# A change to a kernel

A Trainium2 kernel in Tile for eight cores. Each change is traced through the code before it is run; then its result is given, and at the end why.

## The reference

~~~python
import numpy as np
import jax
import jax.numpy as jnp
def _softmax(x, axis=-1):
    return jax.nn.softmax(x, axis=axis)
def _gelu(x):
    return jax.nn.gelu(x, approximate=True)
def _silu(x):
    return jax.nn.silu(x)
def _sigmoid(x):
    return jax.nn.sigmoid(x)
def _layernorm(x, axis=-1, eps=1e-05):
    m = jnp.mean(x, axis=axis, keepdims=True)
    v = jnp.var(x, axis=axis, keepdims=True)
    return (x - m) / jnp.sqrt(v + eps)
def _scatter_add(tgt, idx, src, axis=0):
    return tgt.at[idx].add(src)
def _segment_sum(src, seg, n):
    return jax.ops.segment_sum(src, seg, n)
kernel_name = 'mk_xattn_ffn_d1_seqx_r4_e438a9'
def setup_float32(seed: int=0):
    np.random.seed(seed)
    _w = jnp.asarray
    def _rec_inputs():
        import jax
        import jax.numpy as jnp
        _rk = jax.random.key(0)
        x = -1.394e-06 + 0.9999 * jax.random.normal(jax.random.fold_in(_rk, 1), (8, 512, 256), jnp.float32)
        _lenS = 512 - jax.random.randint(jax.random.fold_in(_rk, 7), (8,), 0, max(1, 512 // 4) + 1, jnp.int32)
        _lenS2 = 512 - jax.random.randint(jax.random.fold_in(_rk, 8), (8,), 0, max(1, 512 // 4) + 1, jnp.int32)
        _ctx_1024P = jax.random.normal(jax.random.fold_in(_rk, 11), (8, 16, 256), jnp.float32)
        _ctx_1024c = jax.random.dirichlet(jax.random.fold_in(_rk, 511), 0.3 * jnp.ones((16,), jnp.float32), (8, 512))
        _ctx_1024t = jnp.einsum('bsk,bkd->bsd', _ctx_1024c, _ctx_1024P)
        _ctx_1024t = _ctx_1024t * jax.lax.rsqrt(jnp.mean(jnp.square(_ctx_1024t)) + 1e-12) * 0.953939
        ctx_1024 = -0.000292821 + 1.00034 * (_ctx_1024t + 0.3 * jax.random.normal(jax.random.fold_in(_rk, 611), (8, 512, 256), jnp.float32))
        return (x, ctx_1024)
    x, ctx_1024 = _rec_inputs()
    def _L0_xattn_setup():
        import jax, jax.numpy as jnp
        import numpy as np
        NUM_HEADS = 16
        D_MODEL = 256
        LN_EPS = 1e-05
        key = jax.random.key(0)
        ks = jax.random.split(key, 10)
        B, S, D = (2, 512, D_MODEL)
        s = 1.0 / np.sqrt(D)
        return {'encoded': jax.random.normal(ks[0], (B, S, D), jnp.float32), 'decoded': jax.random.normal(ks[1], (B, S, D), jnp.float32), 'Wq': jax.random.normal(ks[2], (D, D), jnp.float32) * s, 'bq': jax.random.normal(ks[3], (D,), jnp.float32) * s, 'Wk': jax.random.normal(ks[4], (D, D), jnp.float32) * s, 'bk': jax.random.normal(ks[5], (D,), jnp.float32) * s, 'Wv': jax.random.normal(ks[6], (D, D), jnp.float32) * s, 'bv': jax.random.normal(ks[7], (D,), jnp.float32) * s, 'gamma': jnp.ones((D,), jnp.float32), 'beta': jnp.zeros((D,), jnp.float32)}
    _L0_xattn_all = _L0_xattn_setup()
    _L0_xattn_in = {k: v for k, v in _L0_xattn_all.items() if k in ('Wq', 'bq', 'Wk', 'bk', 'Wv', 'bv', 'gamma', 'beta')}
    del _L0_xattn_all
    def _L0_ffn_setup():
        import jax, jax.numpy as jnp
        import numpy as np
        B, S, H, E = (2, 2048, 256, 8)
        SCALE = 0.5
        key = jax.random.key(0)
        k1, k2 = jax.random.split(key)
        x = jax.random.normal(k1, (B, S, H), dtype=jnp.float32)
        gate_w = jax.random.normal(k2, (E, H), dtype=jnp.float32) * 0.02
        coeff = SCALE * (1.0 + 0.05 * jnp.arange(E, dtype=jnp.float32))
        expert_w = coeff[:, None, None] * jnp.eye(H, dtype=jnp.float32)
        return {'x': x, 'gate_w': gate_w, 'expert_w': expert_w}
    _L0_ffn_all = _L0_ffn_setup()
    _L0_ffn_in = {k: v for k, v in _L0_ffn_all.items() if k in ('gate_w', 'expert_w')}
    del _L0_ffn_all
    return {'x': x, 'ctx_1024': ctx_1024, 'L0_xattn_Wq': _L0_xattn_in['Wq'], 'L0_xattn_bq': _L0_xattn_in['bq'], 'L0_xattn_Wk': _L0_xattn_in['Wk'], 'L0_xattn_bk': _L0_xattn_in['bk'], 'L0_xattn_Wv': _L0_xattn_in['Wv'], 'L0_xattn_bv': _L0_xattn_in['bv'], 'L0_xattn_gamma': _L0_xattn_in['gamma'], 'L0_xattn_beta': _L0_xattn_in['beta'], 'L0_ffn_gate_w': _L0_ffn_in['gate_w'], 'L0_ffn_expert_w': _L0_ffn_in['expert_w']}
def reference_float32(x, ctx_1024, L0_xattn_Wq, L0_xattn_bq, L0_xattn_Wk, L0_xattn_bk, L0_xattn_Wv, L0_xattn_bv, L0_xattn_gamma, L0_xattn_beta, L0_ffn_gate_w, L0_ffn_expert_w):
    import jax
    import jax.numpy as jnp
    def _L0_xattn_ref(encoded, decoded, Wq, bq, Wk, bk, Wv, bv, gamma, beta):
        import jax, jax.numpy as jnp
        import numpy as np
        NUM_HEADS = 16
        D_MODEL = 256
        LN_EPS = 1e-05
        B, Sq, D = decoded.shape
        H = NUM_HEADS
        dh = D // H
        q = decoded @ Wq.T + bq
        k = encoded @ Wk.T + bk
        v = encoded @ Wv.T + bv
        q = q.reshape(B, Sq, H, dh).transpose(0, 2, 1, 3)
        k = k.reshape(B, -1, H, dh).transpose(0, 2, 1, 3)
        v = v.reshape(B, -1, H, dh).transpose(0, 2, 1, 3)
        qk = jnp.einsum('bhqd,bhkd->bhqk', q, k)
        qk = jnp.where(jnp.isnan(qk), -jnp.inf, qk)
        attn = jax.nn.softmax(qk, axis=-1)
        attn = jnp.where(jnp.isnan(attn), 0.0, attn)
        v = jnp.where(jnp.isnan(v), 0.0, v)
        z = jnp.einsum('bhqk,bhkd->bhqd', attn, v)
        z = z.reshape(B, Sq, D)
        x = z + decoded
        mu = jnp.mean(x, axis=-1, keepdims=True)
        var = jnp.var(x, axis=-1, keepdims=True)
        return (x - mu) * jax.lax.rsqrt(var + LN_EPS) * gamma + beta
    def _L0_ffn_ref(x, gate_w, expert_w):
        import jax, jax.numpy as jnp
        import numpy as np
        B, S, H, E = (2, 2048, 256, 8)
        SCALE = 0.5
        scores = jnp.einsum('bsh,eh->bse', x, gate_w)
        chosen = jnp.argmax(scores, axis=-1)
        onehot = jax.nn.one_hot(chosen, gate_w.shape[0], dtype=x.dtype)
        expert_out = jnp.einsum('bsh,efh->bsef', x, expert_w)
        return x + jnp.einsum('bsef,bse->bsf', expert_out, onehot)
    x = x + _L0_xattn_ref(ctx_1024, _layernorm(x, axis=-1), L0_xattn_Wq, L0_xattn_bq, L0_xattn_Wk, L0_xattn_bk, L0_xattn_Wv, L0_xattn_bv, L0_xattn_gamma, L0_xattn_beta)
    x = x + _L0_ffn_ref(_layernorm(x, axis=-1), L0_ffn_gate_w, L0_ffn_expert_w)
    return x
_drawn_inputs = setup_float32
def setup_float32(seed=0):
    import zlib
    import numpy as np
    out = dict(_drawn_inputs(seed))
    spreads = {'L0_xattn_gamma': (1.0, 0.2), 'L0_xattn_beta': (0.0, 0.1)}
    factors = {}
    for name, (base, spread) in spreads.items():
        noise = np.random.default_rng([zlib.crc32(name.encode()), seed]).standard_normal(out[name].shape)
        drawn = base * np.exp(spread * noise) if base else spread * noise
        out[name] = jnp.asarray(drawn.astype(out[name].dtype))
    for name, factor in factors.items():
        out[name] = (out[name] * factor).astype(out[name].dtype)
    return out
def setup_inputs():
    return {k: jnp.asarray(v).astype(jnp.bfloat16) for k, v in setup_float32(0).items()}
def reference(**inputs):
    out = reference_float32(**{k: v.astype(jnp.float32) for k, v in inputs.items()})
    return jax.tree.map(lambda v: v.astype(jnp.bfloat16), out)
~~~

## The kernel

This version passes the check below.

~~~python
from concourse import mybir
BF = mybir.dt.bfloat16
F32 = mybir.dt.float32
I32 = mybir.dt.int32
U32 = mybir.dt.uint32
ALU = mybir.AluOpType
AF = mybir.ActivationFunctionType
def input_shard_spec():
    sp = (("core_a", "core_b", "hbm"), None, None)
    return {"x": sp, "ctx_1024": sp}
def kernel(tc, ins, outs):
    nc = tc.nc
    with (
        tc.sbuf_pool(name="const", bufs=1) as cp,
        tc.sbuf_pool(name="work", bufs=2) as wp,
        tc.sbuf_pool(name="ptile", bufs=8) as pp,
        tc.psum_pool(name="spsum", bufs=2) as sp,
        tc.psum_pool(name="apsum", bufs=1) as ap_,
        tc.psum_pool(name="xpsum", bufs=1) as xp,
        tc.psum_pool(name="mpsum", bufs=2) as mp,
        tc.manual_schedule(),
    ):
        _body(tc, nc, ins, outs[0], cp, wp, pp, sp, ap_, xp, mp)
def _body(tc, nc, ins, out, cp, wp, pp, sp, ap_, xp, mp):
    x, ctx = ins["x"], ins["ctx_1024"]
    x_sb = cp.tile([128, 4, 256], BF, name="x_sb")
    ctxT = cp.tile([128, 2, 512], BF, name="ctxT")
    wkT = cp.tile([128, 2, 256], BF, name="wkT")
    wqT = cp.tile([128, 2, 256], BF, name="wqT")
    wvT = cp.tile([128, 2, 256], BF, name="wvT")
    weT = cp.tile([128, 2, 2048], BF, name="weT")
    rows = cp.tile([1, 3, 256], BF, name="rows")
    gb = cp.tile([128, 2, 256], BF, name="gb")
    gw = cp.tile([8, 256], BF, name="gw")
    xr = x[0].rearrange("(c p) f -> p c f", p=128)
    nc.sync.dma_start(out=x_sb[:, 0, :], in_=xr[:, 0, :])
    nc.scalar.dma_start(out=x_sb[:, 1, :], in_=xr[:, 1, :])
    nc.sync.dma_start_transpose(out=ctxT[:], in_=ctx[0])
    nc.sync.dma_start_transpose(out=wkT[:], in_=ins["L0_xattn_Wk"][:, :])
    nc.sync.dma_start_transpose(out=wqT[:], in_=ins["L0_xattn_Wq"][:, :])
    nc.sync.dma_start_transpose(out=wvT[:], in_=ins["L0_xattn_Wv"][:, :])
    nc.sync.dma_start_transpose(out=weT[:], in_=ins["L0_ffn_expert_w"][:, :, :].rearrange("e f h -> (e f) h"))
    onesm = cp.tile([128, 512], BF, name="onesm")
    ident = cp.tile([128, 128], BF, name="ident")
    negI = cp.tile([128, 128], BF, name="negI")
    iota8 = cp.tile([128, 8], F32, name="iota8")
    iotai = cp.tile([128, 9], I32, name="iotai")
    pbit = cp.tile([128, 1], I32, name="pbit")
    mask = cp.tile([128, 2], F32, name="mask")
    V = cp.tile([128, 4, 16, 32], BF, name="V")
    xb = cp.tile([128, 4, 256], BF, name="xb")
    st1 = cp.tile([128, 4, 6], F32, name="st1")
    mv1 = cp.tile([128, 4, 2], F32, name="mv1")
    rs1 = cp.tile([128, 4], F32, name="rs1")
    xn = cp.tile([128, 4, 256], BF, name="xn")
    KT = cp.tile([128, 2, 512], BF, name="KT")
    QT = cp.tile([128, 2, 2, 512], BF, name="QT")
    xnT = cp.tile([128, 2, 512], BF, name="xnT")
    gT = cp.tile([128, 2, 8], BF, name="gT")
    warm = cp.tile([1, 1], F32, name="warm")
    mhalf = cp.tile([128, 4], F32, name="mhalf")
    nc.vector.memset(onesm[:], 1.0)
    nc.vector.memset(mhalf[:], -0.5)
    nc.scalar.activation(out=warm[:], in_=onesm[0:1, 0:1], func=AF.Exp)
    nc.gpsimd.iota(iotai[:, 8:9], [[0, 1]], base=0, channel_multiplier=1)
    nc.gpsimd.dma_start(out=rows[:, 0, :], in_=ins["L0_xattn_bk"][:].unsqueeze(0))
    nc.gpsimd.affine_select(out=ident[:], in_=onesm[:, 0:128], compare_op=ALU.is_equal, fill=0.0, base=0, pattern=[[-1, 128]], channel_multiplier=1)
    nc.gpsimd.dma_start(out=rows[:, 1, :], in_=ins["L0_xattn_bq"][:].unsqueeze(0))
    nc.gpsimd.dma_start(out=x_sb[:, 2:4, :], in_=xr[:, 2:4, :])
    nc.vector.tensor_scalar(out=pbit[:], in0=iotai[:, 8:9], scalar1=16, scalar2=None, op0=ALU.bitwise_and)
    nc.vector.memset(V[:].rearrange("p a b c -> p (a b c)").bitcast(U32), 0)
    nc.vector.tensor_scalar(out=mask[:, 1:2], in0=pbit[:], scalar1=1.0 / 16.0, scalar2=None, op0=ALU.mult)
    nc.vector.tensor_scalar(out=mask[:, 0:1], in0=pbit[:], scalar1=-1.0 / 16.0, scalar2=1.0, op0=ALU.mult, op1=ALU.add)
    def rstd(dst, var):
        nc.vector.tensor_scalar_add(dst, var, 1e-5)
        nc.gpsimd.tensor_tensor(out=dst, in0=dst, in1=mhalf[:, 0 : dst.shape[1]], op=ALU.pow)
    def ln1a(cs):
        for c in cs:
            nc.vector.bn_stats(st1[:, c, :], x_sb[:, c, :])
        for c in cs:
            nc.vector.bn_aggr(mv1[:, c, :], st1[:, c, :])
        lo, hi = cs[0], cs[-1] + 1
        rstd(rs1[:, lo:hi], mv1[:, lo:hi, 1])
    def ln1b(c):
        nc.vector.tensor_scalar(out=xn[:, c, :], in0=x_sb[:, c, :], scalar1=mv1[:, c, 0:1], scalar2=rs1[:, c : c + 1], op0=ALU.subtract, op1=ALU.mult)
    def dummy(k, n=512):
        ps = sp.tile([128, 1024], F32, name="S")
        for _ in range(k):
            nc.tensor.matmul(ps[:, 0:n], lhsT=onesm[:, 0:128], rhs=onesm[:, 0:n], start=True, stop=True, skip_group_check=True)
    def gates():
        gps = mp.tile([128, 512], F32, name="m")
        for b in range(2):
            nc.tensor.matmul(gps[:, b * 8 : b * 8 + 8], lhsT=gw[:, b * 128 : (b + 1) * 128], rhs=ident[0:8, 0:8], start=True, stop=True, skip_group_check=True)
        nc.vector.tensor_copy(gT[:], gps[:, 0:16].rearrange("p (b e) -> p b e", b=2))
    def proj_bias(ps, i, b, n):
        nc.tensor.matmul(ps[:, 0:n], lhsT=rows[:, i, b * 128 : (b + 1) * 128], rhs=onesm[0:1, 0:n], start=True, stop=False)
    def kproj(ps, b, k0, kn, eng):
        for kb in range(2):
            nc.tensor.matmul(ps[:, 0:kn], lhsT=wkT[:, kb, b * 128 : (b + 1) * 128], rhs=ctxT[:, kb, k0 : k0 + kn], start=False, stop=kb == 1)
        if eng == "act":
            nc.scalar.activation(out=KT[:, b, k0 : k0 + kn], in_=ps[:, 0:kn], func=AF.Copy)
        else:
            nc.vector.tensor_copy(KT[:, b, k0 : k0 + kn], ps[:, 0:kn])
    def xtr(cs):
        n = len(cs) * 128
        ps = xp.tile([128, 2, 256], BF, name="x")
        for i, c in enumerate(cs):
            for kb in range(2):
                nc.tensor.transpose(ps[:, kb, i * 128 : (i + 1) * 128], xn[:, c, kb * 128 : (kb + 1) * 128], ident[:])
        nc.vector.tensor_copy(xnT[:, :, cs[0] * 128 : (cs[-1] + 1) * 128], ps[:, :, 0:n])
    def qproj(ps, b, q0, qn, eng="dve"):
        for kb in range(2):
            nc.tensor.matmul(ps[:, 0:qn], lhsT=wqT[:, kb, b * 128 : (b + 1) * 128], rhs=xnT[:, kb, q0 : q0 + qn], start=False, stop=kb == 1)
        for par in range(2):
            if eng == "both" and par == 0:
                nc.scalar.activation(out=QT[:, b, par, q0 : q0 + qn], in_=ps[:, 0:qn], func=AF.Copy, scale=mask[:, par : par + 1])
            else:
                nc.vector.tensor_scalar(out=QT[:, b, par, q0 : q0 + qn], in0=ps[:, 0:qn], scalar1=mask[:, par : par + 1], scalar2=None, op0=ALU.mult)
    def vproj(kc):
        ps = mp.tile([128, 512], F32, name="m")
        for kb in range(2):
            nc.tensor.matmul(ps[:, 0:256], lhsT=ctxT[:, kb, kc * 128 : (kc + 1) * 128], rhs=wvT[:, kb, :], start=kb == 0, stop=False)
        nc.tensor.matmul(ps[:, 0:256], lhsT=onesm[0:1, 0:128], rhs=rows[:, 2, :], start=False, stop=True)
        nc.vector.tensor_copy(V[:, kc, :, 0:16], ps[:, 0:256].rearrange("p (h d) -> p h d", h=16))
    tiles = [(0, (2 * kp, 2 * kp + 1), qq) for qq in range(4) for kp in range(2)]
    tiles += [(c, (kc,), qh) for c in range(1, 4) for qh in range(2) for kc in range(4)]
    def rhs_cols(t, src):
        c, kcs, qq = t
        if c == 0:
            return src[:, qq * 128 : (qq + 1) * 128]
        return src.rearrange("p (r q) -> p q r", q=16)[:, 8 * qq : 8 * qq + 8, :]
    def qk(t):
        c, kcs, qq = t
        b = c // 2
        S = sp.tile([128, 1024], F32, name="S")
        w = 512 // len(kcs) // 2
        for kk, kc in enumerate(kcs):
            for par in range(2):
                for gi in range(2):
                    g = 2 * (c % 2) + gi
                    o = gi * 512 + (kk * 2 + par) * w
                    dst = S[:, o : o + w]
                    if c:
                        dst = dst.rearrange("p (q r) -> p q r", r=32)
                    nc.tensor.matmul(
                        dst,
                        lhsT=KT[32 * g : 32 * g + 32, b, kc * 128 : (kc + 1) * 128],
                        rhs=rhs_cols(t, QT[32 * g : 32 * g + 32, b, par, :]),
                        start=True, stop=True, skip_group_check=True,
                        tile_position=(32 * g, 0),
                    )
        return S
    def ex(S):
        P = pp.tile([128, 1024], BF, name="P")
        nc.scalar.activation(out=P[:], in_=S[:], func=AF.Exp)
        return P
    def pv(acc, P, t):
        c, kcs, qq = t
        w = 512 // len(kcs) // 2
        for kk, kc in enumerate(kcs):
            for hl in range(4):
                gi, par = hl // 2, hl % 2
                o = gi * 512 + (kk * 2 + par) * w
                nc.tensor.matmul(acc[32 * hl : 32 * hl + 32, qq * w : (qq + 1) * w], lhsT=V[:, kc, 4 * c + hl, :], rhs=P[:, o : o + w], start=kc == 0, stop=kc == 3, tile_position=(0, 32 * hl), skip_group_check=True)
    ctxs = {}
    def zpart(c, acc, h):
        if c not in ctxs:
            ctxs[c] = dict(
                zt=wp.tile([128, 16, 32], F32, name="zt"),
                rec=wp.tile([128, 16], F32, name="rec"),
                y=wp.tile([128, 256], BF, name="y"),
                s1=wp.tile([128, 12], F32, name="s1"),
            )
        d = ctxs[c]
        zt, rec, y, s1 = d["zt"], d["rec"], d["y"], d["s1"]
        q = slice(8 * h, 8 * h + 8)
        f = slice(128 * h, 128 * h + 128)
        if c == 0:
            if h == 0:
                nc.vector.transpose(zt[:], acc[:].rearrange("p (r q) -> p q r", q=16))
        else:
            nc.vector.transpose(zt[:, q, :], acc[:, 256 * h : 256 * h + 256].rearrange("p (q r) -> p q r", r=32))
        nc.vector.reciprocal(rec[:, q], zt[:, q, 16])
        eng = nc.vector if c == 3 else nc.gpsimd
        eng.tensor_tensor(out=zt[:, q, 0:16], in0=zt[:, q, 0:16], in1=rec[:, q].unsqueeze(2).to_broadcast([128, 8, 16]), op=ALU.mult)
        eng.tensor_tensor(out=y[:, f].rearrange("p (q d) -> p q d", d=16), in0=zt[:, q, 0:16], in1=xn[:, c, f].rearrange("p (q d) -> p q d", d=16), op=ALU.add)
    def post(c):
        last = c == 3
        d = ctxs[c]
        y, s1 = d["y"], d["s1"]
        m1 = wp.tile([128, 2], F32, name="m1")
        r1 = wp.tile([128, 1], F32, name="r1")
        for h in range(2):
            nc.vector.bn_stats(s1[:, 6 * h : 6 * h + 6], y[:, 128 * h : 128 * h + 128])
        nc.vector.bn_aggr(m1[:], s1[:])
        rstd(r1[:], m1[:, 1:2])
        t = wp.tile([128, 256], F32, name="t")
        nc.vector.scalar_tensor_tensor(out=t[:], in0=y[:], scalar=m1[:, 0:1], in1=gb[:, 0, :], op0=ALU.subtract, op1=ALU.mult)
        yield
        x2 = wp.tile([128, 256], BF, name="x2")
        sm = wp.tile([128, 1], BF, name="sm")
        with nc.allow_low_precision(reason="row sum feeds a bf16 matmul operand"):
            nc.vector.scalar_tensor_tensor(out=x2[:], in0=t[:], scalar=r1[:], in1=xb[:, c, :], op0=ALU.mult, op1=ALU.add, accum_out=sm[:])
        ps = mp.tile([128, 512], F32, name="m")
        for kb in range(2):
            sl = ps[:, kb * 128 : (kb + 1) * 128]
            nc.tensor.matmul(sl, lhsT=x2[:, kb * 128 : (kb + 1) * 128], rhs=ident[:], start=True, stop=False, skip_group_check=True)
            nc.tensor.matmul(sl, lhsT=sm[:].to_broadcast([128, 128]), rhs=negI[:], start=False, stop=True, skip_group_check=True)
        if not last:
            yield
        x2T = wp.tile([128, 2, 128], BF, name="x2T")
        nc.vector.tensor_copy(x2T[:], ps[:, 0:256].rearrange("p (k q) -> p k q", k=2))
        gps = mp.tile([128, 512], F32, name="m")
        for kb in range(2):
            nc.tensor.matmul(gps[:, 0:8], lhsT=x2T[:, kb, :], rhs=gT[:, kb, :], start=kb == 0, stop=kb == 1)
        s2 = wp.tile([128, 6], F32, name="s2")
        m2 = wp.tile([128, 2], F32, name="m2")
        r2 = wp.tile([128, 1], F32, name="r2")
        nc.vector.bn_stats(s2[:], x2[:])
        nc.vector.bn_aggr(m2[:], s2[:])
        rstd(r2[:], m2[:, 1:2])
        if not last:
            yield
        sc = wp.tile([128, 8], F32, name="sc")
        mx = wp.tile([128, 8], F32, name="mx")
        ix = wp.tile([128, 8], U32, name="ix")
        oh = wp.tile([128, 8], F32, name="oh")
        nc.vector.tensor_copy(sc[:], gps[:, 0:8])
        nc.vector.max(mx[:], sc[:])
        nc.vector.max_index(ix[:], mx[:], sc[:])
        nc.vector.tensor_scalar(out=oh[:], in0=iota8[:], scalar1=ix[:, 0:1], scalar2=None, op0=ALU.is_equal)
        sel = xp.tile([128, 512], F32, name="x")
        nc.tensor.matmul(sel[:, 0:256], lhsT=ident[:], rhs=x2[:], start=True, stop=False)
        accq = []
        def accumulate(stop):
            tmp = accq.pop(0)
            for i in range(2):
                nc.tensor.matmul(sel[:, 0:256], lhsT=ident[:], rhs=tmp[:, i, :], start=False, stop=stop and i == 1)
        for n in range(4):
            if last:
                big = sp.tile([128, 1024], F32, name="S") if n % 2 == 0 else big
                eps_ = big[:, (n % 2) * 512 : (n % 2) * 512 + 512]
            else:
                eps_ = mp.tile([128, 512], F32, name="m")[:]
            for kb in range(2):
                nc.tensor.matmul(eps_, lhsT=x2T[:, kb, :], rhs=weT[:, kb, n * 512 : (n + 1) * 512], start=kb == 0, stop=kb == 1)
            tmp = wp.tile([128, 2, 256], BF, name="tmp%d" % n)
            if last and n % 2 == 1:
                for i in range(2):
                    e = 2 * n + i
                    nc.scalar.activation(out=tmp[:, i, :], in_=eps_[:, i * 256 : (i + 1) * 256], func=AF.Copy, scale=oh[:, e : e + 1])
            else:
                nc.vector.tensor_tensor(out=tmp[:], in0=eps_.rearrange("p (e f) -> p e f", e=2), in1=oh[:, 2 * n : 2 * n + 2].unsqueeze(2).to_broadcast([128, 2, 256]), op=ALU.mult)
            accq.append(tmp)
            if not last:
                if n > 0:
                    accumulate(False)
                yield
        while accq:
            accumulate(len(accq) == 1)
        mr = wp.tile([128, 1], F32, name="mr")
        xq = wp.tile([128, 256], BF, name="xq")
        nc.vector.tensor_tensor(out=mr[:], in0=m2[:, 0:1], in1=r2[:], op=ALU.mult)
        nc.vector.tensor_scalar(out=xq[:], in0=x2[:], scalar1=mr[:], scalar2=None, op0=ALU.subtract)
        if not last:
            yield
        o = wp.tile([128, 256], BF, name="o")
        nc.vector.scalar_tensor_tensor(out=o[:], in0=sel[:, 0:256], scalar=r2[:], in1=xq[:], op0=ALU.mult, op1=ALU.add)
        every = wp.tile([128, 8, 256], BF, name="every")
        with tc.collective(replica_groups=[list(range(8))], shared_outs=[every[:]], sems=1) as cc:
            (recv,) = cc.sems
            cc.remote_dma_broadcast_einops(every[:], o[:], remote_sem=recv, repeat="R p f -> S p R f")
            cc.wait_inc(recv, 16, acquire=[every[:]])
        nc.sync.dma_start(out=out[:, c * 128 : (c + 1) * 128, :].rearrange("r p f -> p r f"), in_=every[:])
    dummy(7)
    ln1a([0])
    kps = mp.tile([128, 512], F32, name="m")
    proj_bias(kps, 0, 0, 256)
    qps = mp.tile([128, 512], F32, name="m")
    proj_bias(qps, 1, 0, 128)
    ln1a([1])
    ln1b(0)
    xtr([0])
    ln1b(1)
    kproj(kps, 0, 0, 256, "act")
    qproj(qps, 0, 0, 128, "both")
    kps = mp.tile([128, 512], F32, name="m")
    proj_bias(kps, 0, 0, 256)
    kproj(kps, 0, 256, 256, "dve")
    S = [qk(tiles[0])]
    nc.gpsimd.dma_start(out=rows[:, 2, :], in_=ins["L0_xattn_bv"][:].unsqueeze(0))
    xtr([1])
    S.append(qk(tiles[1]))
    ln1a([2, 3])
    qps = mp.tile([128, 512], F32, name="m")
    proj_bias(qps, 1, 0, 128)
    qproj(qps, 0, 128, 128)
    nc.gpsimd.dma_start(out=gb[:, 0, :], in_=ins["L0_xattn_gamma"][:].unsqueeze(0).to_broadcast([128, 256]))
    nc.gpsimd.dma_start(out=gb[:, 1, :], in_=ins["L0_xattn_beta"][:].unsqueeze(0).to_broadcast([128, 256]))
    nc.gpsimd.dma_start(out=gw[:], in_=ins["L0_ffn_gate_w"][:, :])
    nc.gpsimd.iota(iotai[:, 0:8], [[1, 8]], base=0, channel_multiplier=0)
    def early():
        ln1b(2)
        ln1b(3)
        vproj(0)
        yield
        xtr([2, 3])
        vproj(1)
        ps = mp.tile([128, 512], F32, name="m")
        proj_bias(ps, 1, 0, 256)
        qproj(ps, 0, 256, 256)
        yield
        nc.vector.memset(V[:, :, :, 16:17], 1.0)
        vproj(2)
        vproj(3)
        yield
        for c in range(4):
            nc.gpsimd.tensor_tensor(out=xb[:, c, :], in0=x_sb[:, c, :], in1=gb[:, 1, :], op=ALU.add)
        nc.vector.tensor_copy(iota8[:], iotai[:, 0:8])
        nc.vector.tensor_scalar(out=negI[:], in0=ident[:], scalar1=-1.0 / 256.0, scalar2=None, op0=ALU.mult)
        yield
        gates()
        yield
        ps = mp.tile([128, 512], F32, name="m")
        proj_bias(ps, 0, 1, 512)
        kproj(ps, 1, 0, 512, "dve")
        yield
        ps = mp.tile([128, 512], F32, name="m")
        proj_bias(ps, 1, 1, 512)
        qproj(ps, 1, 0, 512)
    fillers = [early()]
    def step():
        for g in list(fillers):
            try:
                next(g)
                break
            except StopIteration:
                fillers.remove(g)
    accs = {}
    pend = []
    def drain_pv():
        P, t = pend.pop(0)
        c, kcs, qq = t
        if c not in accs:
            accs[c] = ap_.tile([128, 512], F32, name="acc")
        pv(accs[c], P, t)
        if kcs[-1] == 3:
            if c == 0 and qq == 3:
                zpart(c, accs[c], 0)
                zpart(c, accs[c], 1)
                fillers.append(post(c))
            elif c > 0:
                zpart(c, accs[c], qq)
                if qq == 1:
                    fillers.append(post(c))
    N = len(tiles)
    for n in range(N):
        P = ex(S[n])
        if n == 0:
            step()
        if n + 2 < N:
            S.append(qk(tiles[n + 2]))
        if n >= 4 and n % 2 == 0:
            while pend:
                drain_pv()
        pend.append((P, tiles[n]))
        if n:
            step()
    while pend:
        drain_pv()
    for g in fillers:
        for _ in g:
            pass
~~~

## The check

Each version is built for the chip and then run in the instruction-level simulator with its race detector on. The run must end, and the outputs must be finite and agree with the reference within bounds. A version can fail by a data race, a semaphore race, a deadlock, NaN or inf, wrong values, a read of memory that it has not written, or a refusal by the build. The simulator fills memory that was never written with NaN and refuses most reads of bytes that still belong to an earlier tile. Tile gives a tile its slot at its first write; tiles of one tag take their slots in the order in which the code first writes them, while other ready work may be reordered; a deadlock over slots is found when the kernel is built. The race detector takes semaphore waits and drains, with what follows from them, as order. Queue order serves between TensorE's matmuls and transposes, except in the row-tile case below; on another engine it does not order a compute instruction's write after an earlier compute instruction's read, whatever the distance. It also counts as data races, when nothing orders them, two engines on one PSUM bank and 32-partition quadrant, reads included; two matmuls from different row tiles of one tiling mode into one bank and quadrant; and two Pool instructions in which different Q7 cores both read or both write the same 16 partitions, the cores being counted from each operand's start partition. A wait on an engine's compute instruction covers its earlier compute instructions. Most reads of SBUF or PSUM bytes last written under another tensor's name are refused, padding included.

## Change 1, to the kernel above

~~~diff
--- before.py
+++ after.py
@@ -5,6 +5,7 @@
 U32 = mybir.dt.uint32
 ALU = mybir.AluOpType
 AF = mybir.ActivationFunctionType
+ET = mybir.EngineType
 def input_shard_spec():
     sp = (("core_a", "core_b", "hbm"), None, None)
     return {"x": sp, "ctx_1024": sp}
@@ -14,14 +15,13 @@
         tc.sbuf_pool(name="const", bufs=1) as cp,
         tc.sbuf_pool(name="work", bufs=2) as wp,
         tc.sbuf_pool(name="ptile", bufs=8) as pp,
-        tc.psum_pool(name="spsum", bufs=2) as sp,
+        tc.psum_pool(name="spsum", bufs=3) as sp,
         tc.psum_pool(name="apsum", bufs=1) as ap_,
-        tc.psum_pool(name="xpsum", bufs=1) as xp,
-        tc.psum_pool(name="mpsum", bufs=2) as mp,
-        tc.manual_schedule(),
+        tc.psum_pool(name="mpsum", bufs=1) as mp,
+        tc.manual_schedule(engines={ET.Pool, ET.Activation, ET.SP}),
     ):
-        _body(tc, nc, ins, outs[0], cp, wp, pp, sp, ap_, xp, mp)
-def _body(tc, nc, ins, out, cp, wp, pp, sp, ap_, xp, mp):
+        _body(tc, nc, ins, outs[0], cp, wp, pp, sp, ap_, mp)
+def _body(tc, nc, ins, out, cp, wp, pp, sp, ap_, mp):
     x, ctx = ins["x"], ins["ctx_1024"]
     x_sb = cp.tile([128, 4, 256], BF, name="x_sb")
     ctxT = cp.tile([128, 2, 512], BF, name="ctxT")
@@ -29,7 +29,10 @@
     wqT = cp.tile([128, 2, 256], BF, name="wqT")
     wvT = cp.tile([128, 2, 256], BF, name="wvT")
     weT = cp.tile([128, 2, 2048], BF, name="weT")
-    rows = cp.tile([1, 3, 256], BF, name="rows")
+    rows = cp.tile([1, 2, 16, 2, 16], BF, name="rows")
+    rowv = cp.tile([1, 256], BF, name="rowv")
+    wkD = cp.tile([128, 2, 16, 2, 16], BF, name="wkD")
+    wqD = cp.tile([128, 2, 16, 2, 16], BF, name="wqD")
     gb = cp.tile([128, 2, 256], BF, name="gb")
     gw = cp.tile([8, 256], BF, name="gw")
     xr = x[0].rearrange("(c p) f -> p c f", p=128)
@@ -44,33 +47,28 @@
     ident = cp.tile([128, 128], BF, name="ident")
     negI = cp.tile([128, 128], BF, name="negI")
     iota8 = cp.tile([128, 8], F32, name="iota8")
-    iotai = cp.tile([128, 9], I32, name="iotai")
-    pbit = cp.tile([128, 1], I32, name="pbit")
-    mask = cp.tile([128, 2], F32, name="mask")
+    iotai = cp.tile([128, 8], I32, name="iotai")
     V = cp.tile([128, 4, 16, 32], BF, name="V")
     xb = cp.tile([128, 4, 256], BF, name="xb")
     st1 = cp.tile([128, 4, 6], F32, name="st1")
     mv1 = cp.tile([128, 4, 2], F32, name="mv1")
     rs1 = cp.tile([128, 4], F32, name="rs1")
     xn = cp.tile([128, 4, 256], BF, name="xn")
-    KT = cp.tile([128, 2, 512], BF, name="KT")
-    QT = cp.tile([128, 2, 2, 512], BF, name="QT")
+    KT = cp.tile([128, 4, 512], BF, name="KT")
+    QT = cp.tile([128, 4, 512], BF, name="QT")
     xnT = cp.tile([128, 2, 512], BF, name="xnT")
+    biasc = cp.tile([128, 8], F32, name="biasc")
     gT = cp.tile([128, 2, 8], BF, name="gT")
     warm = cp.tile([1, 1], F32, name="warm")
     mhalf = cp.tile([128, 4], F32, name="mhalf")
     nc.vector.memset(onesm[:], 1.0)
     nc.vector.memset(mhalf[:], -0.5)
     nc.scalar.activation(out=warm[:], in_=onesm[0:1, 0:1], func=AF.Exp)
-    nc.gpsimd.iota(iotai[:, 8:9], [[0, 1]], base=0, channel_multiplier=1)
-    nc.gpsimd.dma_start(out=rows[:, 0, :], in_=ins["L0_xattn_bk"][:].unsqueeze(0))
+    nc.gpsimd.dma_start(out=rows[:, 0], in_=ins["L0_xattn_bk"][:].rearrange("(h d) -> h d", d=16).unsqueeze(1).to_broadcast([16, 2, 16]).unsqueeze(0))
     nc.gpsimd.affine_select(out=ident[:], in_=onesm[:, 0:128], compare_op=ALU.is_equal, fill=0.0, base=0, pattern=[[-1, 128]], channel_multiplier=1)
-    nc.gpsimd.dma_start(out=rows[:, 1, :], in_=ins["L0_xattn_bq"][:].unsqueeze(0))
+    nc.gpsimd.dma_start(out=rows[:, 1], in_=ins["L0_xattn_bq"][:].rearrange("(h d) -> h d", d=16).unsqueeze(1).to_broadcast([16, 2, 16]).unsqueeze(0))
     nc.gpsimd.dma_start(out=x_sb[:, 2:4, :], in_=xr[:, 2:4, :])
-    nc.vector.tensor_scalar(out=pbit[:], in0=iotai[:, 8:9], scalar1=16, scalar2=None, op0=ALU.bitwise_and)
     nc.vector.memset(V[:].rearrange("p a b c -> p (a b c)").bitcast(U32), 0)
-    nc.vector.tensor_scalar(out=mask[:, 1:2], in0=pbit[:], scalar1=1.0 / 16.0, scalar2=None, op0=ALU.mult)
-    nc.vector.tensor_scalar(out=mask[:, 0:1], in0=pbit[:], scalar1=-1.0 / 16.0, scalar2=1.0, op0=ALU.mult, op1=ALU.add)
     def rstd(dst, var):
         nc.vector.tensor_scalar_add(dst, var, 1e-5)
         nc.gpsimd.tensor_tensor(out=dst, in0=dst, in1=mhalf[:, 0 : dst.shape[1]], op=ALU.pow)
@@ -83,85 +81,76 @@
         rstd(rs1[:, lo:hi], mv1[:, lo:hi, 1])
     def ln1b(c):
         nc.vector.tensor_scalar(out=xn[:, c, :], in0=x_sb[:, c, :], scalar1=mv1[:, c, 0:1], scalar2=rs1[:, c : c + 1], op0=ALU.subtract, op1=ALU.mult)
+    def dupw(eng, dst, src, h0, h1):
+        for j in range(2):
+            eng.tensor_copy(dst[:, :, h0:h1, j, :], src[:, :, 16 * h0 : 16 * h1].rearrange("p k (h d) -> p k h d", d=16))
+    def dup(ap, c):
+        return ap[:, 4 * c : 4 * c + 4].rearrange("p h j d -> p (h j d)")
     def dummy(k, n=512):
-        ps = sp.tile([128, 1024], F32, name="S")
+        ps = ap_.tile([128, 512], F32, name="acc")
         for _ in range(k):
             nc.tensor.matmul(ps[:, 0:n], lhsT=onesm[:, 0:128], rhs=onesm[:, 0:n], start=True, stop=True, skip_group_check=True)
+    def biases(bps):
+        for i in range(2):
+            for c in range(4):
+                j = 4 * i + c
+                nc.tensor.matmul(bps[:, j : j + 1], lhsT=dup(rows[:, i], c), rhs=onesm[0:1, 0:1], start=True, stop=True, skip_group_check=True)
+        nc.vector.tensor_copy(biasc[:], bps[:, 0:8])
     def gates():
         gps = mp.tile([128, 512], F32, name="m")
         for b in range(2):
             nc.tensor.matmul(gps[:, b * 8 : b * 8 + 8], lhsT=gw[:, b * 128 : (b + 1) * 128], rhs=ident[0:8, 0:8], start=True, stop=True, skip_group_check=True)
         nc.vector.tensor_copy(gT[:], gps[:, 0:16].rearrange("p (b e) -> p b e", b=2))
-    def proj_bias(ps, i, b, n):
-        nc.tensor.matmul(ps[:, 0:n], lhsT=rows[:, i, b * 128 : (b + 1) * 128], rhs=onesm[0:1, 0:n], start=True, stop=False)
-    def kproj(ps, b, k0, kn, eng):
+    def proj(dst, i, w, src, ps, c, o, n, eng):
         for kb in range(2):
-            nc.tensor.matmul(ps[:, 0:kn], lhsT=wkT[:, kb, b * 128 : (b + 1) * 128], rhs=ctxT[:, kb, k0 : k0 + kn], start=False, stop=kb == 1)
+            nc.tensor.matmul(ps[:, 0:n], lhsT=dup(w[:, kb], c), rhs=src[:, kb, o : o + n], start=kb == 0, stop=kb == 1, skip_group_check=True)
+        bias = biasc[:, 4 * i + c : 4 * i + c + 1]
         if eng == "act":
-            nc.scalar.activation(out=KT[:, b, k0 : k0 + kn], in_=ps[:, 0:kn], func=AF.Copy)
-        else:
-            nc.vector.tensor_copy(KT[:, b, k0 : k0 + kn], ps[:, 0:kn])
-    def xtr(cs):
+            nc.scalar.activation(out=dst[:, c, o : o + n], in_=ps[:, 0:n], func=AF.Identity, bias=bias, scale=1.0)
+        else:
+            nc.vector.tensor_scalar(out=dst[:, c, o : o + n], in0=ps[:, 0:n], scalar1=bias, scalar2=None, op0=ALU.add)
+    def xtr(pool, nm, cs):
         n = len(cs) * 128
-        ps = xp.tile([128, 2, 256], BF, name="x")
+        ps = pool.tile([128, 2, 256], BF, name="xps", tag=nm)
         for i, c in enumerate(cs):
             for kb in range(2):
                 nc.tensor.transpose(ps[:, kb, i * 128 : (i + 1) * 128], xn[:, c, kb * 128 : (kb + 1) * 128], ident[:])
         nc.vector.tensor_copy(xnT[:, :, cs[0] * 128 : (cs[-1] + 1) * 128], ps[:, :, 0:n])
-    def qproj(ps, b, q0, qn, eng="dve"):
+    def vproj(kc, ps):
         for kb in range(2):
-            nc.tensor.matmul(ps[:, 0:qn], lhsT=wqT[:, kb, b * 128 : (b + 1) * 128], rhs=xnT[:, kb, q0 : q0 + qn], start=False, stop=kb == 1)
-        for par in range(2):
-            if eng == "both" and par == 0:
-                nc.scalar.activation(out=QT[:, b, par, q0 : q0 + qn], in_=ps[:, 0:qn], func=AF.Copy, scale=mask[:, par : par + 1])
-            else:
-                nc.vector.tensor_scalar(out=QT[:, b, par, q0 : q0 + qn], in0=ps[:, 0:qn], scalar1=mask[:, par : par + 1], scalar2=None, op0=ALU.mult)
-    def vproj(kc):
-        ps = mp.tile([128, 512], F32, name="m")
-        for kb in range(2):
-            nc.tensor.matmul(ps[:, 0:256], lhsT=ctxT[:, kb, kc * 128 : (kc + 1) * 128], rhs=wvT[:, kb, :], start=kb == 0, stop=False)
-        nc.tensor.matmul(ps[:, 0:256], lhsT=onesm[0:1, 0:128], rhs=rows[:, 2, :], start=False, stop=True)
-        nc.vector.tensor_copy(V[:, kc, :, 0:16], ps[:, 0:256].rearrange("p (h d) -> p h d", h=16))
-    tiles = [(0, (2 * kp, 2 * kp + 1), qq) for qq in range(4) for kp in range(2)]
-    tiles += [(c, (kc,), qh) for c in range(1, 4) for qh in range(2) for kc in range(4)]
-    def rhs_cols(t, src):
-        c, kcs, qq = t
-        if c == 0:
-            return src[:, qq * 128 : (qq + 1) * 128]
-        return src.rearrange("p (r q) -> p q r", q=16)[:, 8 * qq : 8 * qq + 8, :]
+            nc.tensor.matmul(ps, lhsT=ctxT[:, kb, kc * 128 : (kc + 1) * 128], rhs=wvT[:, kb, :], start=kb == 0, stop=False, skip_group_check=True)
+        nc.tensor.matmul(ps, lhsT=onesm[0:1, 0:128], rhs=rowv[:], start=False, stop=True, skip_group_check=True)
+        nc.vector.tensor_copy(V[:, kc, :, 0:16], ps.rearrange("p (h d) -> p h d", h=16))
+    pairs = [(0, (0, 1, 2, 3), qq) for qq in range(4)]
+    pairs += [(c, (2 * kp, 2 * kp + 1), qh) for c in range(1, 4) for qh in range(2) for kp in range(2)]
+    NP = len(pairs)
     def qk(t):
         c, kcs, qq = t
-        b = c // 2
-        S = sp.tile([128, 1024], F32, name="S")
-        w = 512 // len(kcs) // 2
+        S = [sp.tile([128, 1024], F32, name="S") for _ in range(2)]
+        w = 512 // len(kcs)
         for kk, kc in enumerate(kcs):
-            for par in range(2):
-                for gi in range(2):
-                    g = 2 * (c % 2) + gi
-                    o = gi * 512 + (kk * 2 + par) * w
-                    dst = S[:, o : o + w]
-                    if c:
-                        dst = dst.rearrange("p (q r) -> p q r", r=32)
-                    nc.tensor.matmul(
-                        dst,
-                        lhsT=KT[32 * g : 32 * g + 32, b, kc * 128 : (kc + 1) * 128],
-                        rhs=rhs_cols(t, QT[32 * g : 32 * g + 32, b, par, :]),
-                        start=True, stop=True, skip_group_check=True,
-                        tile_position=(32 * g, 0),
-                    )
+            for hl in range(4):
+                o = (hl % 2) * 512 + kk * w
+                dst = S[hl // 2][:, o : o + w]
+                src = QT[32 * hl : 32 * hl + 32, c, :]
+                if c:
+                    dst = dst.rearrange("p (q r) -> p q r", r=32)
+                    src = src.rearrange("p (r q) -> p q r", q=16)[:, 8 * qq : 8 * qq + 8, :]
+                else:
+                    src = src[:, qq * 128 : (qq + 1) * 128]
+                nc.tensor.matmul(dst, lhsT=KT[32 * hl : 32 * hl + 32, c, kc * 128 : (kc + 1) * 128], rhs=src, start=True, stop=True, skip_group_check=True, tile_position=(32 * hl, 0))
         return S
     def ex(S):
         P = pp.tile([128, 1024], BF, name="P")
-        nc.scalar.activation(out=P[:], in_=S[:], func=AF.Exp)
+        nc.scalar.activation(out=P[:], in_=S[:], func=AF.Exp, scale=0.5)
         return P
     def pv(acc, P, t):
         c, kcs, qq = t
-        w = 512 // len(kcs) // 2
+        w = 512 // len(kcs)
         for kk, kc in enumerate(kcs):
             for hl in range(4):
-                gi, par = hl // 2, hl % 2
-                o = gi * 512 + (kk * 2 + par) * w
-                nc.tensor.matmul(acc[32 * hl : 32 * hl + 32, qq * w : (qq + 1) * w], lhsT=V[:, kc, 4 * c + hl, :], rhs=P[:, o : o + w], start=kc == 0, stop=kc == 3, tile_position=(0, 32 * hl), skip_group_check=True)
+                o = (hl % 2) * 512 + kk * w
+                nc.tensor.matmul(acc[32 * hl : 32 * hl + 32, qq * w : (qq + 1) * w], lhsT=V[:, kc, 4 * c + hl, :], rhs=P[hl // 2][:, o : o + w], start=kc == 0, stop=kc == 3, tile_position=(0, 32 * hl), skip_group_check=True)
     ctxs = {}
     def zpart(c, acc, h):
         if c not in ctxs:
@@ -181,17 +170,16 @@
         else:
             nc.vector.transpose(zt[:, q, :], acc[:, 256 * h : 256 * h + 256].rearrange("p (q r) -> p q r", r=32))
         nc.vector.reciprocal(rec[:, q], zt[:, q, 16])
-        eng = nc.vector if c == 3 else nc.gpsimd
+        eng = nc.gpsimd if h == 0 or c < 3 else nc.vector
         eng.tensor_tensor(out=zt[:, q, 0:16], in0=zt[:, q, 0:16], in1=rec[:, q].unsqueeze(2).to_broadcast([128, 8, 16]), op=ALU.mult)
         eng.tensor_tensor(out=y[:, f].rearrange("p (q d) -> p q d", d=16), in0=zt[:, q, 0:16], in1=xn[:, c, f].rearrange("p (q d) -> p q d", d=16), op=ALU.add)
+        nc.vector.bn_stats(s1[:, 6 * h : 6 * h + 6], y[:, f])
     def post(c):
         last = c == 3
         d = ctxs[c]
         y, s1 = d["y"], d["s1"]
         m1 = wp.tile([128, 2], F32, name="m1")
         r1 = wp.tile([128, 1], F32, name="r1")
-        for h in range(2):
-            nc.vector.bn_stats(s1[:, 6 * h : 6 * h + 6], y[:, 128 * h : 128 * h + 128])
         nc.vector.bn_aggr(m1[:], s1[:])
         rstd(r1[:], m1[:, 1:2])
         t = wp.tile([128, 256], F32, name="t")
@@ -201,18 +189,28 @@
         sm = wp.tile([128, 1], BF, name="sm")
         with nc.allow_low_precision(reason="row sum feeds a bf16 matmul operand"):
             nc.vector.scalar_tensor_tensor(out=x2[:], in0=t[:], scalar=r1[:], in1=xb[:, c, :], op0=ALU.mult, op1=ALU.add, accum_out=sm[:])
-        ps = mp.tile([128, 512], F32, name="m")
+        if not last:
+            yield
+        m = mp.tile([128, 512], F32, name="m")
         for kb in range(2):
-            sl = ps[:, kb * 128 : (kb + 1) * 128]
+            sl = m[:, kb * 128 : (kb + 1) * 128]
             nc.tensor.matmul(sl, lhsT=x2[:, kb * 128 : (kb + 1) * 128], rhs=ident[:], start=True, stop=False, skip_group_check=True)
             nc.tensor.matmul(sl, lhsT=sm[:].to_broadcast([128, 128]), rhs=negI[:], start=False, stop=True, skip_group_check=True)
+        x2T = wp.tile([128, 2, 128], BF, name="x2T")
+        nc.vector.tensor_copy(x2T[:], m[:, 0:256].rearrange("p (k q) -> p k q", k=2))
         if not last:
             yield
-        x2T = wp.tile([128, 2, 128], BF, name="x2T")
-        nc.vector.tensor_copy(x2T[:], ps[:, 0:256].rearrange("p (k q) -> p k q", k=2))
-        gps = mp.tile([128, 512], F32, name="m")
+        gps = m[:, 256:264]
         for kb in range(2):
-            nc.tensor.matmul(gps[:, 0:8], lhsT=x2T[:, kb, :], rhs=gT[:, kb, :], start=kb == 0, stop=kb == 1)
+            nc.tensor.matmul(gps, lhsT=x2T[:, kb, :], rhs=gT[:, kb, :], start=kb == 0, stop=kb == 1, skip_group_check=True)
+        sc = wp.tile([128, 8], F32, name="sc")
+        mx = wp.tile([128, 8], F32, name="mx")
+        ix = wp.tile([128, 8], U32, name="ix")
+        oh = wp.tile([128, 8], F32 if last else BF, name="ohl" if last else "oh")
+        nc.vector.tensor_copy(sc[:], gps)
+        nc.vector.max(mx[:], sc[:])
+        nc.vector.max_index(ix[:], mx[:], sc[:])
+        nc.vector.tensor_scalar(out=oh[:], in0=iota8[:], scalar1=ix[:, 0:1], scalar2=None, op0=ALU.is_equal)
         s2 = wp.tile([128, 6], F32, name="s2")
         m2 = wp.tile([128, 2], F32, name="m2")
         r2 = wp.tile([128, 1], F32, name="r2")
@@ -221,51 +219,56 @@
         rstd(r2[:], m2[:, 1:2])
         if not last:
             yield
-        sc = wp.tile([128, 8], F32, name="sc")
-        mx = wp.tile([128, 8], F32, name="mx")
-        ix = wp.tile([128, 8], U32, name="ix")
-        oh = wp.tile([128, 8], F32, name="oh")
-        nc.vector.tensor_copy(sc[:], gps[:, 0:8])
-        nc.vector.max(mx[:], sc[:])
-        nc.vector.max_index(ix[:], mx[:], sc[:])
-        nc.vector.tensor_scalar(out=oh[:], in0=iota8[:], scalar1=ix[:, 0:1], scalar2=None, op0=ALU.is_equal)
-        sel = xp.tile([128, 512], F32, name="x")
-        nc.tensor.matmul(sel[:, 0:256], lhsT=ident[:], rhs=x2[:], start=True, stop=False)
-        accq = []
-        def accumulate(stop):
-            tmp = accq.pop(0)
-            for i in range(2):
-                nc.tensor.matmul(sel[:, 0:256], lhsT=ident[:], rhs=tmp[:, i, :], start=False, stop=stop and i == 1)
-        for n in range(4):
-            if last:
-                big = sp.tile([128, 1024], F32, name="S") if n % 2 == 0 else big
-                eps_ = big[:, (n % 2) * 512 : (n % 2) * 512 + 512]
-            else:
-                eps_ = mp.tile([128, 512], F32, name="m")[:]
-            for kb in range(2):
-                nc.tensor.matmul(eps_, lhsT=x2T[:, kb, :], rhs=weT[:, kb, n * 512 : (n + 1) * 512], start=kb == 0, stop=kb == 1)
-            tmp = wp.tile([128, 2, 256], BF, name="tmp%d" % n)
-            if last and n % 2 == 1:
+        mr = wp.tile([128, 1], F32, name="mr")
+        xq = wp.tile([128, 256], BF, name="xq")
+        if last:
+            sel = m[:, 0:256]
+            nc.tensor.matmul(sel, lhsT=ident[:], rhs=x2[:], start=True, stop=False, skip_group_check=True)
+            tmps = []
+            for n in range(4):
+                if n % 2 == 0:
+                    big = sp.tile([128, 1024], F32, name="S")
+                e_ = big[:, (n % 2) * 512 : (n % 2) * 512 + 512]
+                for kb in range(2):
+                    nc.tensor.matmul(e_, lhsT=x2T[:, kb, :], rhs=weT[:, kb, n * 512 : (n + 1) * 512], start=kb == 0, stop=kb == 1)
+                tmp = wp.tile([128, 2, 256], BF, name="tmp%d" % n)
+                if n % 2 == 1:
+                    for i in range(2):
+                        e = 2 * n + i
+                        nc.scalar.activation(out=tmp[:, i, :], in_=e_[:, i * 256 : (i + 1) * 256], func=AF.Copy, scale=oh[:, e : e + 1])
+                else:
+                    nc.vector.tensor_tensor(out=tmp[:], in0=e_.rearrange("p (e f) -> p e f", e=2), in1=oh[:, 2 * n : 2 * n + 2].unsqueeze(2).to_broadcast([128, 2, 256]), op=ALU.mult)
+                tmps.append(tmp)
+            for n, tmp in enumerate(tmps):
+                for i in range(2):
+                    nc.tensor.matmul(sel, lhsT=ident[:], rhs=tmp[:, i, :], start=False, stop=n == 3 and i == 1, skip_group_check=True)
+        else:
+            sel = m[:, 256:512]
+            for n in range(4):
+                ohb = m[:, 0:256]
                 for i in range(2):
                     e = 2 * n + i
-                    nc.scalar.activation(out=tmp[:, i, :], in_=eps_[:, i * 256 : (i + 1) * 256], func=AF.Copy, scale=oh[:, e : e + 1])
-            else:
-                nc.vector.tensor_tensor(out=tmp[:], in0=eps_.rearrange("p (e f) -> p e f", e=2), in1=oh[:, 2 * n : 2 * n + 2].unsqueeze(2).to_broadcast([128, 2, 256]), op=ALU.mult)
-            accq.append(tmp)
-            if not last:
-                if n > 0:
-                    accumulate(False)
+                    nc.tensor.matmul(ohb[:, i * 128 : (i + 1) * 128], lhsT=oh[:, e : e + 1].to_broadcast([128, 128]), rhs=ident[:], start=True, stop=True, skip_group_check=True)
+                xm = wp.tile([128, 2, 2, 128], BF, name="xm")
+                nc.vector.tensor_tensor(
+                    out=xm[:],
+                    in0=ohb.rearrange("p (e q) -> p e q", e=2).unsqueeze(1).to_broadcast([128, 2, 2, 128]),
+                    in1=x2T[:].unsqueeze(2).to_broadcast([128, 2, 2, 128]),
+                    op=ALU.mult,
+                )
+                for i in range(2):
+                    e = 2 * n + i
+                    for kb in range(2):
+                        nc.tensor.matmul(sel, lhsT=xm[:, kb, i, :], rhs=weT[:, kb, e * 256 : (e + 1) * 256], start=e == 0 and kb == 0, stop=e == 7 and kb == 1, skip_group_check=True)
                 yield
-        while accq:
-            accumulate(len(accq) == 1)
-        mr = wp.tile([128, 1], F32, name="mr")
-        xq = wp.tile([128, 256], BF, name="xq")
         nc.vector.tensor_tensor(out=mr[:], in0=m2[:, 0:1], in1=r2[:], op=ALU.mult)
-        nc.vector.tensor_scalar(out=xq[:], in0=x2[:], scalar1=mr[:], scalar2=None, op0=ALU.subtract)
-        if not last:
-            yield
+        if last:
+            nc.vector.tensor_scalar(out=xq[:], in0=x2[:], scalar1=mr[:], scalar2=None, op0=ALU.subtract)
+        else:
+            nc.vector.tensor_scalar(out=xq[:], in0=x2[:], scalar1=r2[:], scalar2=mr[:], op0=ALU.mult, op1=ALU.subtract)
+            nc.vector.tensor_tensor(out=xq[:], in0=xq[:], in1=x2[:], op=ALU.add)
         o = wp.tile([128, 256], BF, name="o")
-        nc.vector.scalar_tensor_tensor(out=o[:], in0=sel[:, 0:256], scalar=r2[:], in1=xq[:], op0=ALU.mult, op1=ALU.add)
+        nc.vector.scalar_tensor_tensor(out=o[:], in0=sel, scalar=r2[:], in1=xq[:], op0=ALU.mult, op1=ALU.add)
         every = wp.tile([128, 8, 256], BF, name="every")
         with tc.collective(replica_groups=[list(range(8))], shared_outs=[every[:]], sems=1) as cc:
             (recv,) = cc.sems
@@ -274,76 +277,78 @@
         nc.sync.dma_start(out=out[:, c * 128 : (c + 1) * 128, :].rearrange("r p f -> p r f"), in_=every[:])
     dummy(7)
     ln1a([0])
-    kps = mp.tile([128, 512], F32, name="m")
-    proj_bias(kps, 0, 0, 256)
-    qps = mp.tile([128, 512], F32, name="m")
-    proj_bias(qps, 1, 0, 128)
+    m0 = mp.tile([128, 512], F32, name="m")
+    biases(m0)
     ln1a([1])
     ln1b(0)
-    xtr([0])
+    dupw(nc.vector, wkD, wkT, 0, 4)
+    xtr(ap_, "acc", [0])
+    dupw(nc.vector, wqD, wqT, 0, 4)
     ln1b(1)
-    kproj(kps, 0, 0, 256, "act")
-    qproj(qps, 0, 0, 128, "both")
-    kps = mp.tile([128, 512], F32, name="m")
-    proj_bias(kps, 0, 0, 256)
-    kproj(kps, 0, 256, 256, "dve")
-    S = [qk(tiles[0])]
-    nc.gpsimd.dma_start(out=rows[:, 2, :], in_=ins["L0_xattn_bv"][:].unsqueeze(0))
-    xtr([1])
-    S.append(qk(tiles[1]))
+    S0 = sp.tile([128, 1024], F32, name="S")
+    proj(KT, 0, wkD, ctxT, S0[:, 0:512], 0, 0, 512, "act")
+    proj(QT, 1, wqD, xnT, S0[:, 512:1024], 0, 0, 128, "dve")
+    S = qk(pairs[0])
+    xtr(ap_, "acc", [1])
+    m1_ = mp.tile([128, 512], F32, name="m")
+    proj(QT, 1, wqD, xnT, m1_, 0, 128, 128, "dve")
+    nc.gpsimd.dma_start(out=rowv[:], in_=ins["L0_xattn_bv"][:].unsqueeze(0))
     ln1a([2, 3])
-    qps = mp.tile([128, 512], F32, name="m")
-    proj_bias(qps, 1, 0, 128)
-    qproj(qps, 0, 128, 128)
+    ln1b(2)
+    ln1b(3)
     nc.gpsimd.dma_start(out=gb[:, 0, :], in_=ins["L0_xattn_gamma"][:].unsqueeze(0).to_broadcast([128, 256]))
     nc.gpsimd.dma_start(out=gb[:, 1, :], in_=ins["L0_xattn_beta"][:].unsqueeze(0).to_broadcast([128, 256]))
     nc.gpsimd.dma_start(out=gw[:], in_=ins["L0_ffn_gate_w"][:, :])
-    nc.gpsimd.iota(iotai[:, 0:8], [[1, 8]], base=0, channel_multiplier=0)
+    dupw(nc.gpsimd, wkD, wkT, 4, 16)
+    dupw(nc.gpsimd, wqD, wqT, 4, 16)
+    nc.gpsimd.iota(iotai[:], [[1, 8]], base=0, channel_multiplier=0)
+    def kq(i, c):
+        ps = mp.tile([128, 512], F32, name="m")
+        if i == 0:
+            proj(KT, 0, wkD, ctxT, ps, c, 0, 512, "dve")
+        else:
+            proj(QT, 1, wqD, xnT, ps, c, 0, 512, "dve")
     def early():
-        ln1b(2)
-        ln1b(3)
-        vproj(0)
-        yield
-        xtr([2, 3])
-        vproj(1)
+        xtr(ap_, "acc", [2, 3])
         ps = mp.tile([128, 512], F32, name="m")
-        proj_bias(ps, 1, 0, 256)
-        qproj(ps, 0, 256, 256)
+        proj(QT, 1, wqD, xnT, ps, 0, 256, 256, "dve")
+        yield
+        ps = mp.tile([128, 512], F32, name="m")
+        vproj(0, ps[:, 0:256])
+        vproj(1, ps[:, 256:512])
         yield
         nc.vector.memset(V[:, :, :, 16:17], 1.0)
-        vproj(2)
-        vproj(3)
-        yield
+        ps = mp.tile([128, 512], F32, name="m")
+        vproj(2, ps[:, 0:256])
+        vproj(3, ps[:, 256:512])
+        yield
+        kq(0, 1)
+        yield
+        kq(1, 1)
         for c in range(4):
             nc.gpsimd.tensor_tensor(out=xb[:, c, :], in0=x_sb[:, c, :], in1=gb[:, 1, :], op=ALU.add)
-        nc.vector.tensor_copy(iota8[:], iotai[:, 0:8])
+        nc.vector.tensor_copy(iota8[:], iotai[:])
         nc.vector.tensor_scalar(out=negI[:], in0=ident[:], scalar1=-1.0 / 256.0, scalar2=None, op0=ALU.mult)
         yield
         gates()
         yield
-        ps = mp.tile([128, 512], F32, name="m")
-        proj_bias(ps, 0, 1, 512)
-        kproj(ps, 1, 0, 512, "dve")
-        yield
-        ps = mp.tile([128, 512], F32, name="m")
-        proj_bias(ps, 1, 1, 512)
-        qproj(ps, 1, 0, 512)
+        for c in (2, 3):
+            for i in range(2):
+                kq(i, c)
+                yield
     fillers = [early()]
     def step():
         for g in list(fillers):
             try:
                 next(g)
-                break
             except StopIteration:
                 fillers.remove(g)
     accs = {}
-    pend = []
-    def drain_pv():
-        P, t = pend.pop(0)
-        c, kcs, qq = t
+    def do_pv(k, Ps):
+        c, kcs, qq = pairs[k]
         if c not in accs:
             accs[c] = ap_.tile([128, 512], F32, name="acc")
-        pv(accs[c], P, t)
+        pv(accs[c], Ps, pairs[k])
         if kcs[-1] == 3:
             if c == 0 and qq == 3:
                 zpart(c, accs[c], 0)
@@ -353,21 +358,20 @@
                 zpart(c, accs[c], qq)
                 if qq == 1:
                     fillers.append(post(c))
-    N = len(tiles)
-    for n in range(N):
-        P = ex(S[n])
-        if n == 0:
-            step()
-        if n + 2 < N:
-            S.append(qk(tiles[n + 2]))
-        if n >= 4 and n % 2 == 0:
-            while pend:
-                drain_pv()
-        pend.append((P, tiles[n]))
-        if n:
-            step()
-    while pend:
-        drain_pv()
-    for g in fillers:
-        for _ in g:
-            pass
+    Ps = {}
+    for k in range(NP):
+        P0 = ex(S[0])
+        nS = qk(pairs[k + 1]) if k + 1 < NP else None
+        P1 = ex(S[1])
+        Ps[k] = (P0, P1)
+        S = nS
+        if k == 2:
+            do_pv(0, Ps[0])
+            do_pv(1, Ps[1])
+        elif k > 2:
+            do_pv(k - 1, Ps[k - 1])
+        step()
+        step()
+    do_pv(NP - 1, Ps[NP - 1])
+    while fillers:
+        step()
~~~

### Trace

1. The diff in order.
 - Pools: `spsum` 2→3 bufs, `xpsum` removed, `mpsum` 2→1. `manual_schedule` now names Pool, Activation and SP only.
 - Tiles: `rows` is duplicated per head; `rowv`, `wkD`, `wqD` and `biasc` are new; `mask` and `pbit` go; `KT` and `QT` become [128, 4, 512].
 - Helpers: `dupw`, `dup`, `biases` and `proj` replace the masked projections. `xtr` moves to tag `acc`. `vproj` takes a half bank.
 - `qk`/`ex`/`pv`: pairs of S tiles, four row tiles, `scale=0.5`.
 - `zpart`: `bn_stats` moves in, and the engine choice changes.
 - `post`: one `m` tile carries the transpose, gate scores, one-hot broadcast and `sel`. The non-last path masks `x2T` and accumulates experts straight into `sel`.
 - Main: reordered prologue, `early` with ten segments, `step` advances every filler, loop over 16 pairs.

2. PSUM space. An S tile is 1024 fp32 = 4 KiB = 2 banks, and three slots make 6. `acc` and `m` add 1 each, so 8 of 8 banks are used. It fits exactly.

3. Can the three S slots cycle? `S0` takes slot 0 for the two projections. `qk(pairs[0])` takes slots 1 and 2. At k=0, `P0 = ex(S[0])` precedes `qk(pairs[1])`; its first tile takes slot 0, whose projections have been read by then, and its second takes the slot `ex` released. `ex(S[1])` then frees the third. A middle trip repeats this. At the end `big` is written twice with no S outstanding. There is no cycle.

4. Row-tile collisions in `qk`: `o = (hl % 2) * 512 + kk * w` and `S[hl // 2]`. For c=0, w=128 and kk=0..3; for c>0, w=256 and kk=0..1. Thus hl 0 and 1 use the two banks of S[0], and hl 2 and 3 the two banks of S[1]. Each row tile has its own bank. A slot's reuse waits for the exponential that read all its matmuls, so row tiles of successive owners are ordered too.

5. Does one `m` slot deadlock between `early` and `post`? Two steps run per k. `early` runs segments 1 to 8 in k=0..3, with `kq(0,3)` and `kq(1,3)` in k=4. `do_pv(3)` appends post(0) at k=4; its first two segments touch no `m`, because a new `yield` precedes `m = mp.tile`. Its `m` is first written at k=5, when `early` only ends. Its segments 3 to 9 run from k=5 to the first step of k=8. post(1) is appended at k=8 and writes its `m` at k=9. post(2) is appended at k=12 and writes `m` at k=13; its ninth segment runs in the first step of the tail, in which post(3) runs only its first segment. The `m` lifetimes never overlap in code order.

6. Producers before readers. `V` is filled by segments 2 and 3 (k=0 second step, k=1 first), with the ones column in segment 3, ahead of `do_pv(0)` at k=2. QT columns 256:512 for chunk 0 come in segment 1, before `qk(pairs[2])` at k=1. Chunk 1 is projected in segments 4 and 5 by k=2, before `qk(pairs[4])` at k=3. `acc` serves the dummy, three transposes and then accs[0], each read before the next is written. `wkD` and `wqD` heads 0..3 come from VectorE and heads 4..15 from Pool, before use. `biasc` is written in `biases`. No unwritten read shows.

7. Score arithmetic. `dupw` and the duplicated `rows` put each head's 16 features twice in 32 rows, biases included. Each dot product is therefore doubled, and `scale=0.5` in the exponential restores it. The change is exact.

8. `vproj` halves: group 0 in columns 0:256 is finished before group 1's `start=True` clears the bank's bits. VectorE reading 0:256 while TensorE writes 256:512 shares a bank, which Tile serializes within a tensor. The transposes and `gps` in `m` are likewise finished groups in sequence.

9. The non-last expert loop. `sel = m[:, 256:512]` and `ohb = m[:, 0:256]` lie in one [128, 512] fp32 tile: 2 KiB per partition, one bank. Does any matmul open a group in this bank while `sel` is still accumulating? The `sel` matmuls use `start=e == 0 and kb == 0`, `stop=e == 7 and kb == 1`, so the group is open over all n. Each trip also issues two `ohb` matmuls with `start=True, stop=True`. The Trainium skill's PSUM page states that a first matmul clears written-bits over the whole 2 KiB bank in every quadrant it writes, keeping the data, and that a later matmul without that flag overwrites where the bit is clear.

10. By hand. n=0: `ohb` starts clear the bits; `sel` at e=0, kb=0 starts; e=0 kb=1 and both kb of e=1 add. n=1: `ohb` has M=128, hence all four quadrants, and clears the bits of columns 256:512 too. Then e=2, kb=0 has `start=False`, finds clear bits and overwrites, losing e=0 and 1. The next three add. n=2 loses e=2 and 3 the same way, and n=3 loses e=4 and 5. At the end `sel` holds only experts 6 and 7.

11. Could scheduling save it? Moving all `ohb` matmuls ahead would need `ohb` to be overwritten before `xm` reads it; the four trips reuse the same columns, and the xm read orders them. Each trip's `sel` matmuls in turn need that trip's `xm`. `skip_group_check=True` on these matmuls silences the simulator's group check, and the hardware reports nothing.

12. Size of the error. A token whose chosen expert is 0..5 gets zero in `sel`, since the masked `x2T` is zero for experts 6 and 7. The output then lacks 0.5 to 0.625 times the normalised row. This affects c=0, 1, 2, three quarters of the rows. Values stay finite. For c=3, `sel` occupies `m` while the experts use `big`, with no other start in the bank, so that chunk is right.

13. Remaining places. The new `xq` forms x2·r2 − mr, then adds x2, matching `sel` without the identity term. The `xm` multiply has one PSUM input and one SBUF input, legal for VectorE. `oh` in bf16 holds exact 0 and 1.

14. Weighing: slots, banks and producers close; the cleared written-bits of the open `sel` group are certain on every schedule. The forecast is a run that ends with finite, wrong outputs.

Verdict before the run: it gives wrong values (chance of passing: 3 in 100).

### Result

The version gave wrong values.

~~~text
AssertionError: relative error 1.230992e-01 > 2e-2
assert 0.12309923441985071 < 0.02
~~~

## Trying a fix

Steps 9 and 10 found this: the later `ohb` starts clear `sel`'s bits, leaving experts 6 and 7 in chunks 0 to 2. The message's relative error 0.1231 against 2e-2 fits step 12's missing share. The repair must open `sel` only after the last `ohb` start.

~~~diff
--- before.py
+++ after.py
@@ -245,4 +245,5 @@
         else:
             sel = m[:, 256:512]
+            xms = []
             for n in range(4):
                 ohb = m[:, 0:256]
@@ -250,5 +251,6 @@
                     e = 2 * n + i
                     nc.tensor.matmul(ohb[:, i * 128 : (i + 1) * 128], lhsT=oh[:, e : e + 1].to_broadcast([128, 128]), rhs=ident[:], start=True, stop=True, skip_group_check=True)
-                xm = wp.tile([128, 2, 2, 128], BF, name="xm")
+                xm = wp.tile([128, 2, 2, 128], BF, name="xm%d" % n)
+                xms.append(xm)
                 nc.vector.tensor_tensor(
                     out=xm[:],
@@ -257,9 +259,10 @@
                     op=ALU.mult,
                 )
+                yield
+            for n in range(3, -1, -1):
                 for i in range(2):
                     e = 2 * n + i
                     for kb in range(2):
-                        nc.tensor.matmul(sel, lhsT=xm[:, kb, i, :], rhs=weT[:, kb, e * 256 : (e + 1) * 256], start=e == 0 and kb == 0, stop=e == 7 and kb == 1, skip_group_check=True)
-                yield
+                        nc.tensor.matmul(sel, lhsT=xms[n][:, kb, i, :], rhs=weT[:, kb, e * 256 : (e + 1) * 256], start=n == 3 and i == 0 and kb == 0, stop=n == 0 and i == 1 and kb == 1, skip_group_check=True)
         nc.vector.tensor_tensor(out=mr[:], in0=m2[:, 0:1], in1=r2[:], op=ALU.mult)
         if last:
~~~

All `ohb` starts precede `sel`: its first matmul reads the n=3 mask product, which follows the last `ohb` matmuls by data, so no reordering can break it. The sixteen `sel` matmuls then add without another start in the bank. Four `xm` tags with two slots take 8 KiB per partition instead of 2 KiB, and SBUF has room. The yields and the `m` lifetime stay. The remaining risk is a smaller fault hidden by the first. Chance of passing: 88 in 100.

The patched version passed the check.

The pass confirms the cause; the patched version was not run on a chip. The patch cures the fault and keeps the masked-`x2T` scheme. "The repair must open `sel` only after the last `ohb` start" is too strong: trip sums closed separately and added by VectorE would also do. It takes 6 KiB more per partition. No run tested the reversed expert order alone.

## Why change 1 failed

The deciding rule comes from the Trainium skill's PSUM page: a starting matmul clears the written-bits over the whole bank in each quadrant it writes, and the next matmul without start overwrites there. Before the change `sel` had its own bank in `xpsum`, and the expert products used `mpsum` or `spsum`, so no start fell inside the open group.

A chip would give wrong values too: the page reports this loss as measured on trn2, without an error.

The trace in hindsight. The forecast was right. Steps 9 and 10 decided it and hold. Step 6 is loose where it has every `acc` owner read, since nothing reads the tile of `dummy`, without effect here. The recounts hold: 8 banks, ten `early` segments, post(0) appended at k=4, post(2) ending in the tail, and a coefficient of 0.5 to 0.625 for experts 0 to 5.

Step 11 is thin. It does not say what keeps the `ohb` matmuls of trip 1 behind the `sel` matmuls of trip 0, with TensorE outside `manual_schedule`. The bank closes it: `ohb` and `sel` lie in one bank of one tile, `m`, where Tile gives two TensorE instructions queue order, that of the code, so the losses listed in step 10 hold on every schedule.

In the patched version the reversed expert loop also puts `sel` behind the last `ohb` start: its first `sel` matmul reads the product of the last `ohb` pair. The patched version leaves the prologue, the slots of `S`, `acc` and `m`, and `qk` as the change wrote them.

To carry over. When a change packs several matmul groups into one PSUM bank with `skip_group_check=True`, list every `start=True` issued between the first and last matmul of each open accumulation, disjoint columns included, because a start clears the written-bits of the whole bank in the quadrants it writes.
